# A change to a kernel

A Trainium2 kernel in Tile for eight cores. Each change is traced through the code before it is run; then its result is given, and at the end why.

## The inputs

From the reference program:

~~~python
kernel_name = 'mk_adaln_d1_jaxref_r4_a59ed6'
~~~

The reference program's inputs, by name, type and shape, before any split over the cores:

~~~text
L0_attn_x: bfloat16 [1, 2048, 1024]
L0_attn_A_log: bfloat16 [1024, 16]
L0_attn_D: bfloat16 [1024]
L0_attn_x_proj_w: bfloat16 [64, 1024]
L0_attn_dt_proj_w: bfloat16 [1024, 32]
L0_attn_dt_proj_b: bfloat16 [1024]
L0_ffn_gate_w: bfloat16 [2752, 1024]
L0_ffn_up_w: bfloat16 [2752, 1024]
L0_ffn_down_w: bfloat16 [1024, 2752]
L0_ffn_gate_a: bfloat16 [16, 1024]
L0_ffn_gate_b: bfloat16 [2752, 16]
L0_ffn_up_a: bfloat16 [16, 1024]
L0_ffn_up_b: bfloat16 [2752, 16]
L0_ffn_down_a: bfloat16 [16, 2752]
L0_ffn_down_b: bfloat16 [1024, 16]
L0_c: bfloat16 [1, 1024]
L0_wmod: bfloat16 [1024, 6144]
~~~

## The kernel

This version passes the check below. Parts that the changes do not touch are left out, as marked.

~~~python
import concourse.bass as bass
import concourse.tile as tile
from concourse import mybir
from concourse.masks import make_identity
BF = mybir.dt.bfloat16
F32 = mybir.dt.float32
ALU = mybir.AluOpType
ACT = mybir.ActivationFunctionType
AX = mybir.AxisListType
GROUPS = [list(range(8))]
MESH = ("core_a", "core_b", "hbm")
D = 1024
NT = 2048
NS = 16
HO = 344
HS = [128, 128, 88]
EPS = 1e-5
CHUNKS = [256, 256, 384, 384, 512, 256]
DVE_HC = (6, 7, 14, 15)
DVE_HC0 = (0, 1, 2, 3, 6, 7, 8, 9, 12, 13, 14, 15)
def input_shard_spec():
    return {
# ... lines 23 to 34 left out
def kernel(tc, ins, outs):
# ... lines 36 to 40 left out
    cst = tc.tile_pool(name="cst", bufs=1)
    scn = tc.tile_pool(name="scn", bufs=2)
    psp = tc.tile_pool(name="psp", bufs=1, space=bass.MemoryType.PSUM)
    ffe = tc.tile_pool(name="ffe", bufs=1)
    with cst as cst, scn as scn, psp as psp, ffe as ffe:
        ident = cst.tile([128, 128], BF, name="ident")
        onec = cst.tile([128, 1], BF, name="onec")
        mhalf = cst.tile([128, 1], F32, name="mhalf")
        hn = cst.tile([128, NS, 512], BF, name="hn")
        hTo = cst.tile([128, NT], BF, name="hTo")
        xTo = cst.tile([128, 8, 256], BF, name="xTo")
        dt = cst.tile([128, NT], F32, name="dt")
        Aneg = cst.tile([128, NS], F32, name="Aneg")
        dtb = cst.tile([128, 1], F32, name="dtb")
        gao = cst.tile([128, 1], F32, name="gao")
        cbo = cst.tile([128, 1], F32, name="cbo")
        BT = cst.tile([128, 16, NS], BF, name="BT")
        dgD = cst.tile([128, 128], BF, name="dgD")
        gT = cst.tile([128, 8, HO], BF, name="gT")
        uT = cst.tile([128, 8, HO], BF, name="uT")
        dT = cst.tile([128, 3, D], BF, name="dT")
        wb = cst.tile([2, 2, HO], BF, name="wb")
        bc_dram = nc.dram_tensor("bc_dram", [16, 8, 256], BF)
        pro_cm = tc.tile_pool(name="pro", bufs=1)
        pro = pro_cm.__enter__()
        ms_cm = tc.manual_schedule()
        ms_cm.__enter__()
        xn = pro.tile([128, 2, D], BF, name="xn")
        cT = pro.tile([128, 8], BF, name="cT")
        al = pro.tile([128, NS], BF, name="al")
        wm = pro.tile([128, 8, 256], BF, name="wm")
        wx = pro.tile([64, D], BF, name="wx")
        dd = pro.tile([128, 1], BF, name="dd")
        dw = pro.tile([128, 32], BF, name="dw")
        db_ = pro.tile([128, 1], BF, name="db_")
# ... lines 76 to 85 left out
        p["gub"] = pro.tile([128, 2, 3, 112], BF, name="gub")
        nc.gpsimd.memset(p["gub"][:], 0.0)
        for nm in ("gate", "up"):
            t = pro.tile([128, 3, D], BF, name="raw_" + nm)
            nc.gpsimd.memset(t[64:128, 2, :], 0.0)
            p["raw"].append(t)
        def raw_load(j):
            nm = ("gate", "up")[j]
            t = p["raw"][j]
            src = ins[f"L0_ffn_{nm}_w"]
            if j == 1:
                nc.vector.memset(t[0:1, :, 0:1], 0.0)
            for h in range(3):
                if j == 0 and h == 1:
                    return
                nc.sync.dma_start(out=t[:HS[h], h], in_=src[128 * h:128 * h + HS[h], :])
        def raw_rest():
            t = p["raw"][0]
            src = ins["L0_ffn_gate_w"]
            nc.vector.memset(t[0:1, 1:3, 0:1], 0.0)
            for h in range(1, 3):
                nc.sync.dma_start(out=t[:HS[h], h], in_=src[128 * h:128 * h + HS[h], :])
        def lora_load(j):
            nm = ("gate", "up")[j]
            src = ins[f"L0_ffn_{nm}_b"]
            nc.sync.dma_start(out=p["gub"][:, j, 0:2, 96:112], in_=src[0:256, :].rearrange("(k p) r -> p k r", p=128))
            nc.sync.dma_start(out=p["gub"][0:88, j, 2, 96:112], in_=src[256:344, :])
            nc.sync.dma_start(out=p["raw"][j][96:112, 2, :], in_=ins[f"L0_ffn_{nm}_a"][:, :])
        lora_load(0)
        wg = pro.tile([128, 4, 8, 128], BF, name="wg")
# ... lines 116 to 121 left out
        warm = cst.tile([128, 512], BF, name="warm")
        nc.vector.memset(warm[:], 0.0)
        junk = psp.tile([128, 512], F32, name="junk", tag="z", bufs=1)
        def spin(n):
            for _ in range(n):
                nc.tensor.matmul(junk[:], warm[:, 0:128], warm[:], start=True, stop=True, skip_group_check=True)
        spin(10)
        def lora_t():
            for j in range(2):
                nc.gpsimd.tensor_copy(p["gub"][0:88, j, 2, 0:88], ident[0:88, 0:88])
            tail = p["tail"] = pro.tile([112, 2, HO], BF, name="tail")
            bp = psp.tile([112, 2, 3, 128], BF, name="bpp", tag="sm")
            for j in range(2):
                for k in range(3):
                    m = HS[k]
                    nc.tensor.transpose(bp[:, j, k, :m], p["gub"][:m, j, k, :], ident[:m, :m])
            for j in range(2):
                nc.scalar.copy(tail[:, j, :], bp[:, j].rearrange("p k t -> p (k t)")[:, :HO])
        def w_in(j, k):
            wp = psp.tile([128, 512], F32, name="wp", tag="gu", bufs=3)
            r = p["raw"][j]
            d = slice(128 * k, 128 * k + 128)
            nc.tensor.matmul(wp[:, :HO], r[0:112, 2, d], p["tail"][:, j, :], start=True, stop=False, skip_group_check=True)
            for h in range(2):
                nc.tensor.matmul(wp[:, 128 * h:128 * h + 128], r[:, h, d], ident[:], start=False, stop=(h == 1), skip_group_check=True)
            p["w", j, k] = wp
        def w_in2(j, k, eng="A"):
            o, i = (gT, uT)[j][:, k, :], p["w", j, k][:, :HO]
            if j:
                (nc.scalar.copy if eng == "A" else nc.vector.tensor_copy)(o, i)
            elif eng == "A":
                nc.scalar.mul(o, i, 0.5)
            else:
                nc.vector.tensor_scalar(o, i, 0.5, None, ALU.mult)
        xh = pro.tile([128, 2, D], BF, name="xh")
        xhT = pro.tile([128, 8, 256], BF, name="xhT", tag="xT")
        th = pro.tile([128, 8], F32, name="th")
        sc = pro.tile([128, 8], BF, name="sc")
        epst = pro.tile([128, 1], F32, name="epst")
        sqd = pro.tile([128, 1], F32, name="sqd")
# ... lines 162 to 166 left out
        mv = pro.tile([128, 2, 2], F32, name="mv")
        rs = pro.tile([128, 2], F32, name="rs")
        for a in range(2):
            st = pro.tile([128, 2, 6], F32, name="st", tag="st", bufs=2)
# ... lines 171 to 179 left out
        wxT = pro.tile([128, 8, 64], BF, name="wxT")
        wxp = psp.tile([128, 8, 64], BF, name="wxp", tag="gu", bufs=3)
# ... lines 182 to 184 left out
        hps = [psp.tile([128, 4, 2, 128], BF, name="hp", tag="gu", bufs=3) for _ in range(2)]
        mp = psp.tile([128, 2], F32, name="mp", tag="sm")
# ... lines 187 to 193 left out
        ms = pro.tile([128, 2], F32, name="ms")
        nc.vector.tensor_copy(ms[:], mp[:])
        raw_rest()
        mg = pro.tile([128, 8, 2], F32, name="mg")
# ... lines 198 to 207 left out
        dwp = psp.tile([32, 128], BF, name="dwp", tag="gu", bufs=3)
        nc.tensor.transpose(dwp[:], dw[:], ident[:])
        dwT = pro.tile([32, 128], BF, name="dwT")
# ... lines 211 to 213 left out
        ca1 = pro.tile([128, 8], F32, name="ca1")
        sab = pro.tile([128, 8], BF, name="sab")
        nc.vector.tensor_copy(sab[:], mall[:, 0:8])
        nc.vector.tensor_scalar(ca1[:], mall[:, 8:16], 1.0, None, ALU.add)
        wxs = pro.tile([128, 8, 64], BF, name="wxs")
# ... lines 219 to 221 left out
        xb = psp.tile([64, 1], F32, name="xb", tag="sm")
        for k in range(8):
            nc.tensor.matmul(xb[:], wxT[:, k, :], sab[:, k:k + 1], start=(k == 0), stop=(k == 7))
        xpp = psp.tile([64, 256], F32, name="xpp", tag="gu", bufs=3)
        for k in range(8):
            nc.tensor.matmul(xpp[:], wxs[:, k, :], xhT[:, k, :], start=(k == 0), stop=(k == 7))
        xbs = pro.tile([64, 1], F32, name="xbs")
        nc.vector.tensor_copy(xbs[:], xb[:])
        xps = pro.tile([64, 256], BF, name="xps")
        nc.vector.tensor_scalar(xps[:], xpp[:], xbs[:], None, ALU.add)
        raw_load(1)
        spw = pro.tile([128, 1], F32, name="spw")
        nc.scalar.activation(spw[0:64, :], xbs[:], ACT.Softplus)
        xhTo = pro.tile([128, 8, 256], BF, name="xhTo")
        xpd = pro.tile([48, 8, 256], BF, name="xpd")
# ... lines 237 to 245 left out
        gp_ = psp.tile([128, 1], F32, name="gap", tag="sm")
# ... lines 247 to 252 left out
        def clamp(dst, src, n, half):
            sg = pro.tile([128, 8], F32, name="sg", tag="sg", bufs=2)
            nc.vector.tensor_scalar(sg[:, :n], src, 0.0, None, ALU.is_ge)
            nc.vector.tensor_scalar(sg[:, :n], sg[:, :n], 2.0 * half, -1.0 * half, ALU.mult, ALU.add)
            ng = pro.tile([128, 8], F32, name="ng", tag="ng", bufs=2)
            nc.vector.tensor_scalar(ng[:, :n], src, -1.0, 0.25, ALU.mult, ALU.max)
            nc.vector.tensor_tensor(dst, src, ng[:, :n], ALU.max)
            nc.vector.tensor_tensor(dst, dst, sg[:, :n], ALU.mult)
        T0 = [sum(CHUNKS[:c]) for c in range(len(CHUNKS))]
        us, uts = {}, {}
        def make_u(c):
            t0, T = T0[c], CHUNKS[c]
            u = scn.tile([128, 512], BF, name="u", tag="u")
            nc.vector.scalar_tensor_tensor(u[:, :T], dt[:, t0:t0 + T], gao[:], hTo[:, t0:t0 + T], ALU.mult, ALU.mult)
            us[c] = u
        def make_ut(c):
            nb = CHUNKS[c] // 128
            utp = psp.tile([128, 4, 128], BF, name="utp", tag="sm")
            for b in range(nb):
                nc.tensor.transpose(utp[:, b, :], us[c][:, 128 * b:128 * b + 128], ident[:])
            ut = scn.tile([128, 4, 128], BF, name="ut", tag="ut")
            (nc.scalar.copy if c else nc.vector.tensor_copy)(ut[:, :nb], utp[:, :nb])
            uts[c] = ut
        gas = pro.tile([128, 1], F32, name="gas")
        nc.vector.tensor_copy(gas[:], gp_[:])
        clamp(gao[:], gas[:], 1, 1.0)
        gaD = pro.tile([128, 1], F32, name="gaD")
        nc.vector.tensor_tensor(gaD[:], gao[:], dd[:], ALU.mult)
        nc.vector.tensor_scalar(dgD[:], ident[:], gaD[:], None, ALU.mult)
        sao = pro.tile([128, 2], F32, name="sao")
# ... lines 283 to 285 left out
        def modulate(q):
            nc.vector.tensor_scalar(hTo[:, 512 * q:512 * q + 512], xf[:, 512 * q:512 * q + 512], sao[:, 1:2], sao[:, 0:1], ALU.mult, ALU.add)
        modulate(0)
        xd = xpd[:].rearrange("p r t -> p (r t)")
        dps = [psp.tile([128, 512], F32, name="dp", tag=t_, bufs=3) for t_ in ("b", "b", "b", "gu")]
# ... lines 291 to 294 left out
        for q in range(2):
            btp = psp.tile([128, 8, NS], BF, name="btp", tag="gu", bufs=3)
# ... lines 297 to 306 left out
        xTp = pro.tile([128, 8, 256], BF, name="xTp", tag="xT")
        xps_ = {}
        def x_tr(k2):
            hp = psp.tile([128, 2, 2, 128], BF, name="hp2", tag="gu", bufs=3)
            for k in range(2):
                for a in range(2):
                    nc.tensor.transpose(hp[:, k, a, :], xn[:, a, 256 * k2 + 128 * k:256 * k2 + 128 * k + 128], ident[:])
            xps_[k2] = hp
        def x_ev(k2, eng):
            (nc.scalar.copy if eng == "A" else nc.vector.tensor_copy)(xTp[:, 2 * k2:2 * k2 + 2, :], xps_[k2][:].rearrange("p k a t -> p k (a t)"))
        def x_exchange():
            with tc.collective(replica_groups=GROUPS, shared_outs=[xTo[:]], sems=1, stream="a") as cc:
                inc = cc.remote_dma_broadcast_einops(xTo[:], xTp[:], remote_sem=cc.sems[0], rearrange="R p S f -> S p R f")
                cc.wait_inc(cc.sems[0], inc, acquire=[xTo[:]])
        bcv = bc_dram[:].rearrange("k r t -> k (r t)")
        NCH = len(CHUNKS)
        T0 = [sum(CHUNKS[:c]) for c in range(NCH)]
        state = {"ffn": None, "mm": False}
        dgs, cts, ans, hcs, zs = {}, {}, {}, {}, {}
        def load_c(c, q):
            t0, T = T0[c], CHUNKS[c]
            ct = scn.tile([128, 4, 512], BF, name="Ct", tag="Ct", bufs=4)
            nc.sync.dma_start(out=ct[:, :, :T], in_=bcv[4 * q:4 * q + 4, t0:t0 + T].rearrange("n t -> () n t").to_broadcast([128, 4, T]))
            cts[c, q] = ct
        def make_dg0(q):
            for b in range(CHUNKS[0] // 128):
                if q == 0:
                    dgs[0, b] = scn.tile([128, NS, 128], BF, name="db", tag="db", bufs=8)
                nc.gpsimd.affine_select(out=dgs[0, b][:, 4 * q:4 * q + 4, :], in_=BT[:, b, 4 * q:4 * q + 4].rearrange("p n -> p n ()").to_broadcast([128, 4, 128]), pattern=[[0, 4], [-1, 128]], base=0, channel_multiplier=1, compare_op=ALU.is_equal, fill=0.0)
        def make_dg(c, b):
            db = scn.tile([128, NS, 128], BF, name="db", tag="db", bufs=8)
            nc.gpsimd.affine_select(out=db[:], in_=BT[:, T0[c] // 128 + b, :].rearrange("p n -> p n ()").to_broadcast([128, NS, 128]), pattern=[[0, NS], [-1, 128]], base=0, channel_multiplier=1, compare_op=ALU.is_equal, fill=0.0)
            dgs[c, b] = db
        def exp_(c, n):
            t0, T = T0[c], CHUNKS[c]
            an = scn.tile([128, 512], F32, name="an", tag="an", bufs=7)
            nc.scalar.activation(an[:, :T], dt[:, t0:t0 + T], ACT.Exp, scale=Aneg[:, n:n + 1])
            ans[c, n] = an
        bps = {}
        def mul_b(c, n):
            T = CHUNKS[c]
            nb = T // 128
            bp = psp.tile([128, 512], F32, name="bp", tag="b", bufs=3)
            for _ in range(muls[c, n].fill):
                nc.tensor.matmul(bp[:, :T], ident[:], warm[:, :T], start=True, stop=True, skip_group_check=True)
            for b in range(nb):
                nc.tensor.matmul(bp[:, 128 * b:128 * b + 128], uts[c][:, b, :], dgs[c, b][:, n, :], start=True, stop=True, skip_group_check=True)
            bps[c, n] = bp
        def scan_(c, n):
            T = CHUNKS[c]
            init = hn[:, n, CHUNKS[c - 1] - 1:CHUNKS[c - 1]] if c else 0.0
            nc.vector.tensor_tensor_scan(hn[:, n, :T], ans[c, n][:, :T], bps[c, n][:, :T], init, ALU.mult, ALU.add)
        def mul_c(c, n):
            T = CHUNKS[c]
            hc = scn.tile([128, 512], BF, name="hc", tag="hc", bufs=6)
            nc.gpsimd.tensor_tensor(hc[:, :T], hn[:, n, :T], cts[c, n // 4][:, n % 4, :T], ALU.mult)
            hcs[c, n] = hc[:, :T]
        def mul_c2(c, n):
            T = CHUNKS[c]
            ct = cts[c, n // 4]
            hc = scn.tile([128, 2, 512], BF, name="hcv", tag="hcv", bufs=2)
            nc.vector.tensor_tensor(hc[:, :, :T], hn[:, n:n + 2, :T], ct[:, n % 4:n % 4 + 2, :T], ALU.mult)
            hcs[c, n], hcs[c, n + 1] = hc[:, 0, :T], hc[:, 1, :T]
        zcnt = {}
        def sum_z(c, n):
            t0, T = T0[c], CHUNKS[c]
            k = zcnt.get(c, 0)
            zcnt[c] = k + 1
            if k == 0:
                zs[c] = psp.tile([128, 512], F32, name="z", tag="z", bufs=1)
            nc.tensor.matmul(zs[c][:, :T], ident[:], hcs[c, n], start=(k == 0), stop=False, skip_group_check=True)
        def end_z(c):
            t0, T = T0[c], CHUNKS[c]
            nc.tensor.matmul(zs[c][:, :T], dgD[:], hTo[:, t0:t0 + T], start=False, stop=False, skip_group_check=True)
            nc.tensor.matmul(zs[c][:, :T], ident[:], xTo[:].rearrange("p r t -> p (r t)")[:, t0:t0 + T], start=False, stop=True, skip_group_check=True)
        def open_ffn():
            pro_cm.__exit__(None, None, None)
            ffn_cm = tc.tile_pool(name="ffn", bufs=1, reuse_waits="tile")
            state["cm"], state["ffn"] = ffn_cm, ffn_cm.__enter__()
            state["hid"] = [state["ffn"].tile([128, 384], BF, name=f"hid{i}") for i in range(2)]
            state["nh"] = 0
            for h_ in state["hid"]:
                nc.gpsimd.memset(h_[:, HO:384], 0.0)
        def load_wg(j):
            nc.gpsimd.memset(wg[0:1, j, 0, 0:1], 0.0)
            nc.sync.dma_start(out=wg[:, j], in_=wmod[:, bass.ds(pid * 128 + 2048 + 1024 * j, 128)].rearrange("(p k) c -> p k c", p=128))
        def load_down(q):
            if q == 0:
                p["rawd"] = pro.tile([128, 8, HO], BF, name="rawd")
            rawd = p["rawd"]
            nc.gpsimd.memset(rawd[0:1, 4 * q, 0:1], 0.0)
            nc.sync.dma_start(out=rawd[:, 4 * q:4 * q + 4], in_=ins["L0_ffn_down_w"][512 * q:512 * q + 512, :].rearrange("(k p) h -> p k h", p=128))
        def load_lora():
            lda = p["lda"] = pro.tile([16, HO], BF, name="lda")
            nc.gpsimd.memset(lda[0:1, 0:1], 0.0)
            nc.sync.dma_start(out=lda[:], in_=ins["L0_ffn_down_a"][:, :])
            ldb = p["ldb"] = pro.tile([128, 8, 16], BF, name="ldb")
            nc.sync.dma_start(out=ldb[:], in_=ins["L0_ffn_down_b"][:, :].rearrange("(k p) r -> p k r", p=128))
        def late_mod():
            lp = psp.tile([128, 3], F32, name="lp", tag="sm")
            for j in range(3):
                for k in range(8):
                    nc.tensor.matmul(lp[:, j:j + 1], wg[:, j + 1, k, :], sc[:, k:k + 1], start=(k == 0), stop=(k == 7))
            p["lp"] = lp
        def late_mod2():
            lms = pro.tile([128, 3], F32, name="lms")
            nc.vector.tensor_copy(lms[:], p["lp"][:])
            nc.vector.tensor_scalar(cbo[:], lms[:, 1:2], 1.0, None, ALU.add)
            l3 = p["l3"] = pro.tile([128, 3], F32, name="l3")
            nc.vector.tensor_copy(l3[:, 0:1], lms[:, 0:1])
            nc.vector.tensor_scalar(l3[:, 1:2], cbo[:], -1.0, None, ALU.mult)
            clamp(l3[:, 2:3], lms[:, 2:3], 1, 1.0)
        def late_mod2b():
            gba = p["gba"] = pro.tile([128, 8, 3], F32, name="gba")
            with tc.collective(replica_groups=GROUPS, shared_outs=[gba[:]], sems=1, stream="c") as cc:
                inc = cc.remote_dma_broadcast_einops(gba[:], p["l3"][:], remote_sem=cc.sems[0], repeat="R p f -> S p R f")
                cc.wait_inc(cc.sems[0], inc, acquire=[gba[:]])
        def late_mod3():
            sw = p["sw"] = pro.tile([128, 8, 2], BF, name="sw")
            nc.vector.tensor_copy(sw[:], p["gba"][:, :, 0:2])
            dgb = p["dgb"] = pro.tile([128, 8, 128], BF, name="dgb")
            for k in range(8):
                nc.vector.tensor_scalar(dgb[:, k, :], ident[:], p["gba"][:, k, 2:3], None, ALU.mult)
        def late_w(j):
            wp = psp.tile([2, 512], F32, name="wbp", tag="gu", bufs=3)
            for k in range(8):
                nc.tensor.matmul(wp[:, :HO], p["sw"][:, k, :], (gT, uT)[j][:, k, :], start=(k == 0), stop=(k == 7), skip_group_check=True)
            p["wb", j] = wp
        def late_w2(j):
            nc.scalar.copy(wb[:, j, :], p["wb", j][:, :HO])
        def late_mod4():
            dgb = p["dgb"]
            p["dbT"] = pro.tile([16, 8, 128], BF, name="dbT")
            p["dbp"] = {}
            for q in range(2):
                dbp = p["dbp"][q] = psp.tile([16, 4, 128], F32, name="dbp", tag="gu", bufs=3)
                for k in range(4):
                    nc.tensor.matmul(dbp[:, k, :], p["ldb"][:, 4 * q + k, :], dgb[:, 4 * q + k, :], start=True, stop=True, skip_group_check=True)
        def late_mod5():
            for q in range(2):
                dbT, dbp = p["dbT"], p["dbp"][q]
                nc.scalar.copy(dbT[:, 4 * q:4 * q + 4, :], dbp[:])
        def w_out(h, q):
            m = HS[h]
            wp = psp.tile([128, 512], F32, name="wp2", tag="gu", bufs=3)
            nc.tensor.matmul(wp[:m, :], p["lda"][:, 128 * h:128 * h + m], p["dbT"][:, 4 * q:4 * q + 4, :].rearrange("p k t -> p (k t)"), start=True, stop=False, skip_group_check=True)
            for k in range(4):
                nc.tensor.matmul(wp[:m, 128 * k:128 * k + 128], p["rawd"][:, 4 * q + k, 128 * h:128 * h + m], p["dgb"][:, 4 * q + k, :], start=False, stop=(k == 3), skip_group_check=True)
            p["wd", h, q] = wp
        def w_out2(h, q, eng):
            m = HS[h]
            (nc.scalar.copy if eng == "A" else nc.vector.tensor_copy)(dT[:m, h, 512 * q:512 * q + 512], p["wd", h, q][:m, :])
        tasks = []
        XLAT = 0.2
        class Task:
            def __init__(self, eng, dur, fn, deps=(), alloc=(), uses=(), lat=0.0, pri=5.0, key=0.0):
                self.engs = eng if isinstance(eng, dict) else {eng: dur}
                self.fn, self.deps, self.alloc = fn, [d for d in deps if d is not None], list(alloc)
                self.uses = [(self, t_) for t_ in alloc] + list(uses)
                self.lat, self.pri, self.key = lat, pri, key
                self.end, self.eng, self.gone = None, None, False
                self.start = 0.0
                self.id = len(tasks)
                tasks.append(self)
        BUFS = {"Ct": 4, "db": 8, "an": 7, "hc": 6, "hcv": 2, "b": 3, "z": 1, "sm": 1, "gu": 3, "u": 2, "ut": 2, "x1": 3, "sq": 1,
                "ss": 2, "sg": 2, "h2": 2, "rn": 3, "sd": 2, "sT": 3, "hidT": 2, "ha": 2, "tn": 2, "uu": 2, "hid": 2, "pt": 3, "ro": 2, "sr": 2}
        def coll(fn, deps, dur, alloc=(), uses=(), key=0.0, rs=False):
            a = Task("P", 0.7, fn, deps, alloc=alloc, uses=uses, pri=0.0, key=key)
            a.coll = True
            return Task("Y" if rs else "X", dur, None, [a], uses=[(a, t_) for t_ in alloc] + list(uses), lat=1.8, key=key)
        cl = [[Task("X", 1.46 * CHUNKS[c] / 512 + 0.1, lambda c=c, q=q: load_c(c, q), alloc=["Ct"], lat=2.0, pri=1.0, key=c * 16 + 4 * q) for q in range(4)] for c in range(1)]
        ll = [Task("X", 1.46, lambda j=j: load_wg(j), lat=2.0, pri=2.0, key=j) for j in range(1, 4)]
        ll2 = [Task("X", 0.5, load_lora, lat=2.0, pri=2.0, key=4)]
        ll3 = [Task("X", 1.05, lambda q=q: load_down(q), lat=2.0, pri=2.0, key=5 + q) for q in range(2)]
        xe = []
        for k2 in range(4):
            a = Task("T", 0.26, lambda k2=k2: x_tr(k2), alloc=["gu"], pri=1.5, key=k2)
            xe.append(Task({"A": 0.48, "V": 0.6}, 0, lambda eng, k2=k2: x_ev(k2, eng), [a], uses=[(a, "gu")], pri=3.0, key=k2))
        xex = coll(x_exchange, xe, 1.5)
# ... lines 486 to 505 left out
        scans, muls, expt, hct, zt, zend, sqt = {}, {}, {}, {}, {}, {}, {}
# ... lines 507 to 510 left out
        def db_use(c):
            nb = CHUNKS[c] // 128
            return [(dgt[0, 0], "db")] * nb if c == 0 else [(dgt[c, b], "db") for b in range(nb)]
        def plan_scan(c):
            T = CHUNKS[c]
            f, nb = T / 512, T // 128
            K = 16.0 * c
# ... lines 518 to 524 left out
            for n in range(NS):
                k = K + n
                expt[c, n] = Task("A", 0.2 + 0.41 * f, lambda c=c, n=n: exp_(c, n), alloc=["an"], pri=4.0, key=k)
                dd_ = [utt.get(c)] + ([dgt[0, n // 4]] if c == 0 else [dgt[c, b] for b in range(nb)])
                muls[c, n] = Task("T", 0.27 * f, lambda c=c, n=n: mul_b(c, n), dd_, alloc=["b"], uses=([(utt[c], "ut")] if c else []) + db_use(c), pri=0.0, key=k)
                muls[c, n].mb = 0.27 * f
                scans[c, n] = Task("V", (1.18 if c else 1.12) * f + 0.03, lambda c=c, n=n: scan_(c, n), [expt[c, n], muls[c, n]] + ([hct[c - 1, n]] if c else []) + ([scans[c, n - 1]] if n else []), uses=[(expt[c, n], "an"), (muls[c, n], "b")], pri=2.5, key=k)
            for n in range(NS):
                hct[c, n] = Task("P", 1.06 * f + 0.05, lambda c=c, n=n: mul_c(c, n), [scans[c, 15 if n == 14 else n], cl[c][n // 4]], alloc=["hc"], uses=[(cl[c][n // 4], "Ct")], pri=2.0, key=K + n + 0.5)
                zt[c, n] = Task("T", 0.26 * f, lambda c=c, n=n: sum_z(c, n), [hct[c, n]], uses=[(hct[c, n], "hc")], pri=1.0, key=K + n)
                zt[c, n].z = c
            for n in range(0, NS, 2):
                pairs[hct[c, n].id] = pairs[hct[c, n + 1].id] = (c, n)
            zend[c] = Task("T", 0.53 * f, lambda c=c: end_z(c), [zt[c, n] for n in range(NS)] + [xex], pri=1.0, key=K + 16)
        def make_ut_a(c):
            nb = CHUNKS[c] // 128
            utp = psp.tile([128, 4, 128], BF, name="utp", tag="sm")
            for b in range(nb):
                nc.tensor.transpose(utp[:, b, :], us[c][:, 128 * b:128 * b + 128], ident[:])
            uts[c] = utp
        def make_ut_b(c):
            nb = CHUNKS[c] // 128
            ut = scn.tile([128, 4, 128], BF, name="ut", tag="ut")
            nc.scalar.copy(ut[:, :nb], uts[c][:, :nb])
            uts[c] = ut
        def plan_ffn(c):
            T = CHUNKS[c]
# ... lines 552 to 555 left out
            K = 1000.0 * c
            dt_ = "b" if c >= NCH - 2 else "gu"
            def stats():
                x1 = ffe.tile([128, 512], BF, name="x1", tag="x1", bufs=3)
                nc.scalar.copy(x1[:, :T], zs[c][:, :T])
                v["x1"] = x1
            def stats0():
                sq = ffe.tile([128, 512], BF, name="sq", tag="sq", bufs=1)
                nc.scalar.activation(sq[:, :T], zs[c][:, :T], ACT.Square)
                v["sq"] = sq
            def scale():
                h2 = ffe.tile([128, 512], BF, name="h2", tag="h2", bufs=2)
                nc.scalar.activation(h2[:, :T], zs[c][:, :T], ACT.Copy, scale=cbo[:])
                v["h2"] = h2
            def stats1():
                x1, sq = v["x1"], v["sq"]
                sp = psp.tile([128, 4, 2], F32, name="sp", tag="sm")
                for b in range(nb):
                    nc.tensor.matmul(sp[:, b, 0:1], x1[:, 128 * b:128 * b + 128], onec[:], start=True, stop=True, skip_group_check=True)
                    nc.tensor.matmul(sp[:, b, 1:2], sq[:, 128 * b:128 * b + 128], onec[:], start=True, stop=True, skip_group_check=True)
                v["sp"] = sp
            def stats2(eng):
                ss = ffe.tile([128, 4, 2], F32, name="ss", tag="ss", bufs=2)
                (nc.scalar.copy if eng == "A" else nc.vector.tensor_copy)(ss[:, :nb], v["sp"][:, :nb])
                v["ss"] = ss
            def stats3():
                ss = v["ss"]
                sg = ffe.tile([128, 64], F32, name="sg", tag="sg", bufs=2)
                sg = sg[:, :16 * nb].rearrange("p (r b f) -> p r b f", r=8, b=nb)
                with tc.collective(replica_groups=GROUPS, shared_outs=[sg], sems=1, stream="s") as cc:
                    inc = cc.remote_dma_broadcast_einops(sg, ss[:, :nb], remote_sem=cc.sems[0], repeat="R p b f -> S p R b f")
                    cc.wait_inc(cc.sems[0], inc, acquire=[sg])
                v["sg"] = sg
            def norm1():
                sr = ffe.tile([128, 4, 2], F32, name="sr", tag="sr", bufs=2)
                nc.vector.tensor_reduce(sr[:, :nb], v["sg"].rearrange("p r b f -> p b f r"), AX.X, ALU.add)
                m2 = ffe.tile([128, 4], F32, name="m2", tag="m2", bufs=2)
                nc.vector.tensor_tensor(m2[:, :nb], sr[:, :nb, 0], sr[:, :nb, 0], ALU.mult)
                nc.vector.scalar_tensor_tensor(m2[:, :nb], sr[:, :nb, 1], EPS, m2[:, :nb], ALU.add, ALU.subtract)
                v["sr"], v["m2"] = sr, m2
            def pow1():
                rn = ffe.tile([128, 2, 4], F32, name="rn", tag="rn", bufs=3)
                nc.gpsimd.tensor_tensor(rn[:, 0, :nb], v["m2"][:, :nb], mhalf[:].to_broadcast([128, nb]), ALU.pow)
                v["rn"] = rn
            def norm2():
                rn = v["rn"]
                sd = ffe.tile([128, 4, 2], BF, name="sd", tag="sd", bufs=2)
                nc.vector.tensor_tensor(sd[:, :nb, 0], v["m2"][:, :nb], rn[:, 0, :nb], ALU.mult)
                nc.vector.tensor_copy(sd[:, :nb, 1], v["sr"][:, :nb, 0])
                nc.vector.tensor_tensor(rn[:, 1, :nb], rn[:, 0, :nb], rn[:, 0, :nb], ALU.mult)
                v["sd"] = sd
            def norm3():
                sp = psp.tile([2, 4, 128], F32, name="sdp", tag="sm")
                for b in range(nb):
                    nc.tensor.matmul(sp[:, b, :], v["sd"][:, b, :], ident[:], start=True, stop=True, skip_group_check=True)
                v["sdp"] = sp
            def norm4(eng):
                sT = ffe.tile([2, 4, 128], BF, name="sT", tag="sT", bufs=3)
                (nc.scalar.copy if eng == "A" else nc.vector.tensor_copy)(sT[:, :nb], v["sdp"][:, :nb])
                v["sT"] = sT
            def gather():
                if c == 0:
                    open_ffn()
                ffn = state["ffn"]
                ha = ffn.tile([128, 8 * 512], BF, name="ha", tag="ha", bufs=2)
                ha = ha[:, :8 * T].rearrange("p (r t) -> p r t", r=8)
                with tc.collective(replica_groups=GROUPS, shared_outs=[ha], sems=1, stream="h") as cc:
                    inc = cc.remote_dma_broadcast_einops(ha, v["h2"][:, :T], remote_sem=cc.sems[0], repeat="R p f -> S p R f")
                    cc.wait_inc(cc.sems[0], inc, acquire=[ha])
                v["ha"] = ha
            def mm(b, j):
                ps = v[j, b] = psp.tile([128, 512], F32, name="gu", tag="gu", bufs=3)
                W = (gT, uT)[j]
                for k in range(8):
                    nc.tensor.matmul(ps[:, :HO], v["ha"][:, k, 128 * b:128 * b + 128], W[:, k, :], start=(k == 0), stop=False, skip_group_check=True)
            def mm2(b, j):
                nc.tensor.matmul(v[j, b][:, :HO], v["sT"][:, b, :], wb[:, j, :], start=False, stop=True, skip_group_check=True)
            def act_g(b):
                tn = state["ffn"].tile([128, HO], BF, name="tn", tag="tn", bufs=2)
                nc.scalar.activation(tn[:], v[0, b][:, :HO], ACT.Tanh, scale=v["rn"][:, 0, b:b + 1])
                v["t", b] = tn
            def act_g2(b):
                tn = v["t", b]
                nc.vector.scalar_tensor_tensor(tn[:], tn[:], 1.0, v[0, b][:, :HO], ALU.add, ALU.mult)
            def act_u(b):
                uu = state["ffn"].tile([128, HO], BF, name="uu", tag="uu", bufs=2)
                nc.scalar.activation(uu[:], v[1, b][:, :HO], ACT.Copy, scale=v["rn"][:, 1, b:b + 1])
                v["uu", b] = uu
            def act_u2(b):
                v["hid", b] = state["hid"][state["nh"] % 2]
                state["nh"] += 1
                nc.vector.tensor_tensor(v["hid", b][:, :HO], v["t", b][:], v["uu", b][:], ALU.mult)
            def hid_t(b):
                hp = psp.tile([128, 3, 128], BF, name="hidp", tag="gu", bufs=3)
                for k3 in range(3):
                    nc.tensor.transpose(hp[:, k3, :], v["hid", b][:, 128 * k3:128 * k3 + 128], ident[:])
                v["hp", b] = hp
            def hid_e(b, eng):
                hT = state["ffn"].tile([128, 3, 128], BF, name="hidT", tag="hidT", bufs=2)
                (nc.scalar.copy if eng == "A" else nc.vector.tensor_copy)(hT[:], v["hp", b][:])
                v["hT", b] = hT
            def down(b, hh):
                ffn = state["ffn"]
                if "pt" not in v:
                    v["pt"] = ffn.tile([128, 4, D], BF, name="pt", tag="pt", bufs=3)
                dp = psp.tile([128, 512], F32, name="dpp", tag=dt_, bufs=3)
                for k3 in range(3):
                    m = HS[k3]
                    nc.tensor.matmul(dp[:], v["hT", b][:m, k3, :], dT[:m, k3, 512 * hh:512 * hh + 512], start=(k3 == 0), stop=(k3 == 2))
                v["d", b, hh] = dp
            def evac(b, hh, eng):
                (nc.scalar.copy if eng == "A" else nc.vector.tensor_copy)(v["pt"][:, b, 512 * hh:512 * hh + 512], v["d", b, hh][:])
            def resid():
                xp_ = psp.tile([128, 4, 128], BF, name="xr", tag="gu", bufs=3)
                for b in range(nb):
                    nc.tensor.transpose(xp_[:, b, :], v["x1"][:, 128 * b:128 * b + 128], ident[:])
                v["xr"] = xp_
            def resid2():
                xp_ = v["xr"]
                own = v["pt"][:, :nb, bass.ds(pid * 128, 128)]
                nc.vector.tensor_tensor(own, own, xp_[:, :nb], ALU.add)
            def scatter():
                ffn = state["ffn"]
                pt = v["pt"][:, :nb]
                ro = ffn.tile([16, 4, D], BF, name="ro", tag="ro", bufs=2)
                ro = ro[:, :nb]
                with tc.collective(replica_groups=GROUPS, shared_outs=[ro], shared_ins=[pt], sems=1, stream="r") as cc:
                    inc = cc.remote_dma_broadcast_einops(ro, pt, remote_sem=cc.sems[0], reduce="R (S i) b f -> S i b f", op=ALU.add)
                    cc.wait_inc(cc.sems[0], inc, acquire=[ro], acquire_for_writing=[pt])
                v["ro"] = ro
            def spread():
                og = v["pt"][:, :nb]
                with tc.collective(replica_groups=GROUPS, shared_outs=[og], sems=1, stream="o") as cc:
                    inc = cc.remote_dma_broadcast_einops(og, v["ro"], remote_sem=cc.sems[0], repeat="R i b f -> S (R i) b f")
                    cc.wait_inc(cc.sems[0], inc, acquire=[og])
                v["og"] = og
            def store():
                nc.sync.dma_start(out=out[0, t0:t0 + T, :].rearrange("(b p) d -> p b d", p=128), in_=v["og"])
            def ffn_task(eng, dur, fn, deps=(), **kw):
                kw.setdefault("pri", 2.0)
                kw.setdefault("key", K + len(tasks) * 0.001)
                return Task(eng, dur, fn, deps, **kw)
            F = ffn_task
# ... lines 699 to 713 left out
            for b in range(nb):
# ... lines 715 to 724 left out
                ht = F("T", 0.21, lambda b=b: hid_t(b), [vu], alloc=["gu"], uses=[(vu, "hid")], pri=1.9)
                he = F({"A": 0.4, "V": 0.45}, 0, lambda eng, b=b: hid_e(b, eng), [ht], alloc=["hidT"], uses=[(ht, "gu")], pri=1.0)
                for hh in range(2):
                    d = F("T", 0.79, lambda b=b, hh=hh: down(b, hh), [he] + wout, alloc=[dt_] + (["pt"] if dn is None else []), uses=[(he, "hidT")] + ([(dn, "pt")] if dn else []), pri=1.95)
                    dn = dn or d
                    ev.append(F({"A": 0.48, "V": 0.62}, 0, lambda eng, b=b, hh=hh: evac(b, hh, eng), [d], uses=[(d, dt_), (dn, "pt")], pri=1.0))
            rt = F("T", 0.1 * nb, resid, [a0] + [e_.deps[0] for e_ in ev], alloc=["gu"], uses=[(a0, "x1")])
            rv = F("V", 0.6 * f + 0.1, resid2, [rt] + ev, uses=[(rt, "gu"), (dn, "pt")], pri=0.5)
            sc_ = coll(scatter, [rv], 5.9 * f, alloc=["ro"], uses=[(dn, "pt")], key=K, rs=True)
            sp_ = coll(spread, [sc_], 2.9 * f, uses=[(dn, "pt"), (sc_.deps[0], "ro")], key=K)
            st_ = F("X", 2.9 * f, store, [sp_], uses=[(dn, "pt")], lat=2.0)
        zfree = {}
        for c in range(NCH):
            plan_scan(c)
        for c in range(NCH):
            plan_ffn(c)
        users = {}
        for t in tasks:
            for u_ in set((a.id, tg) for a, tg in t.uses):
                users.setdefault(u_, []).append(t)
        slots = {}
        free = {"T": 0.0, "V": 1.3, "A": 0.0, "P": -1.2, "X": -2.0, "Y": 0.0}
        expn = [0, 0]
        pe = [(-3.0, 0.0)]
        def tile_free(u_):
            e = 0.0
            for t in users[u_]:
                if t.gone:
                    continue
                if t.end is None:
                    return None
                e = max(e, t.end + t.lat)
            return e
        def ready(t):
            r = -9.0
            for d in t.deps:
                if d.end is None:
                    return None
                r = max(r, d.end + d.lat)
            if getattr(t, "z", None) is not None and t.z > 0 and not any(zt[t.z, n].end is not None for n in range(NS)):
                for a in zfree[t.z - 1]:
                    if a.end is None:
                        return None
                    r = max(r, a.end)
            need = {}
            for tg in t.alloc:
                need[tg] = need.get(tg, 0) + 1
            for tg, k in need.items():
                h = slots.setdefault(tg, [])
                for i in range(k):
                    j = len(h) + i - BUFS[tg]
                    if j >= 0:
                        e = tile_free(h[j])
                        if e is None:
                            return None
                        r = max(r, e)
            if getattr(t, "coll", False):
                r = max(r, free["X"] - 0.6)
            return r + XLAT
        def prio(t, eng):
            if eng == "A" and t.pri == 4.0:
                return (-1.0 if expn[0] - expn[1] < 3 else 3.5, t.key)
            return (t.pri, t.key)
        first_exp = expt[0, 0]
        order = []
        pend = list(tasks)
        while pend:
# ... lines 792 to 800 left out
            backlog = sum(list(t.engs.values())[0] for r, t in cand.get("P", []) if r <= free["P"] + 0.3)
            behind = backlog + max(0.0, free["P"] - free["V"]) > 2.4
            for r, t in cand.get("P", []):
                    if t.id in pairs and not t.gone and (behind or pairs[t.id][1] == 14):
                        c, n = pairs[t.id]
                        x_, y_ = hct[c, n], hct[c, n + 1]
                        if t is x_ and x_.end is None and y_.end is None and all(scans[c, n + i].end is not None for i in range(2)):
                            h = slots.setdefault("hcv", [])
                            e = 0.0 if len(h) < 2 else tile_free(h[len(h) - 2])
                            if e is not None:
                                cand.setdefault("V", []).append((max(r, scans[c, n + 1].end, e), ("pair", c, n)))
            for eng, lst in cand.items():
                fr = free[eng]
                s0 = min(max(fr, r) for r, t in lst)
                near = [(r, t) for r, t in lst if max(fr, r) <= s0 + 0.02]
                near.sort(key=lambda e: (2.4, 0) if isinstance(e[1], tuple) else prio(e[1], eng))
                if best is None or s0 < best[0]:
                    best = (s0, eng, near[0][1])
            s0, eng, t = best
            if isinstance(t, tuple):
                _, c, n = t
                x_, y_ = hct[c, n], hct[c, n + 1]
                t = Task("V", 0.55 * CHUNKS[c] / 512 + 0.06, lambda c=c, n=n: mul_c2(c, n), [scans[c, n], scans[c, n + 1]], alloc=["hcv"], uses=x_.uses[1:])
                users.setdefault((t.id, "hcv"), []).extend([t, zt[c, n], zt[c, n + 1]])
                users[cl[c][n // 4].id, "Ct"].append(t)
                for o in (x_, y_):
                    o.gone = True
                    o.end = s0 + 0.55 * CHUNKS[c] / 512 + 0.06
                    pend.remove(o)
            else:
                pend.remove(t)
            dur = t.engs[eng]
            if t is first_exp:
                dur += 1.3
            if eng == "T":
                mb = getattr(t, "mb", 0.0)
                if mb:
                    busy = sum(max(0.0, e_ - max(b_, s0 - 3.4)) for b_, e_ in pe[-40:])
                    t.fill = max(1 if t.key < 16 else 0, min(3, int((2.2 - busy) / mb + 0.5)))
                    dur += t.fill * mb
                pe.append((s0, s0 + dur))
# ... lines 842 to 850 left out
        order.sort(key=lambda t: (t.start, t.id))
# ... lines 852 to 861 left out
~~~

## The check

Each version is built for the chip and then run in the instruction-level simulator with its race detector on. The run must end, and the outputs must be finite and agree with the reference within bounds. A version can fail by a data race, a semaphore race, a deadlock, NaN or inf, wrong values, a read of memory that it has not written, or a refusal by the build. The simulator fills memory that was never written with NaN and refuses most reads of bytes that still belong to an earlier tile. Tile gives a tile its slot at its first write; tiles of one tag take their slots in the order in which the code first writes them, while other ready work may be reordered; a deadlock over slots is found when the kernel is built. The race detector takes semaphore waits and drains, with what follows from them, as order. Queue order serves between TensorE's matmuls and transposes, except in the row-tile case below; on another engine it does not order a compute instruction's write after an earlier compute instruction's read, whatever the distance. It also counts as data races, when nothing orders them, two engines on one PSUM bank and 32-partition quadrant, reads included; two matmuls from different row tiles of one tiling mode into one bank and quadrant; and two Pool instructions in which different Q7 cores both read or both write the same 16 partitions, the cores being counted from each operand's start partition. A wait on an engine's compute instruction covers its earlier compute instructions. Most reads of SBUF or PSUM bytes last written under another tensor's name are refused, padding included.

## Change 1, to the kernel above

~~~diff
--- before.py
+++ after.py
@@ -15,6 +15,8 @@
 HO = 344
 HS = [128, 128, 88]
 EPS = 1e-5
+HQ = 5
+FOLD = (0, 1, 2, 3, 4, 5)
 CHUNKS = [256, 256, 384, 384, 512, 256]
 DVE_HC = (6, 7, 14, 15)
 DVE_HC0 = (0, 1, 2, 3, 6, 7, 8, 9, 12, 13, 14, 15)
@@ -356,17 +358,20 @@
             T = CHUNKS[c]
             init = hn[:, n, CHUNKS[c - 1] - 1:CHUNKS[c - 1]] if c else 0.0
             nc.vector.tensor_tensor_scan(hn[:, n, :T], ans[c, n][:, :T], bps[c, n][:, :T], init, ALU.mult, ALU.add)
+        def quad(c, n):
+            if (c, n // 4) not in hcs:
+                hq = scn.tile([128, 2048], BF, name="hq", tag="hq", bufs=HQ)
+                hcs[c, n // 4] = hq[:, :4 * CHUNKS[c]].rearrange("p (n t) -> p n t", n=4)
+            return hcs[c, n // 4]
+        def fold(c, q):
+            nc.gpsimd.dma_start(out=hcs[c, 0].rearrange("p n t -> p (n t)"), in_=hcs[c, q].rearrange("p n t -> p (n t)"), accum_op=ALU.add)
         def mul_c(c, n):
             T = CHUNKS[c]
-            hc = scn.tile([128, 512], BF, name="hc", tag="hc", bufs=6)
-            nc.gpsimd.tensor_tensor(hc[:, :T], hn[:, n, :T], cts[c, n // 4][:, n % 4, :T], ALU.mult)
-            hcs[c, n] = hc[:, :T]
+            nc.gpsimd.tensor_tensor(quad(c, n)[:, n % 4, :], hn[:, n, :T], cts[c, n // 4][:, n % 4, :T], ALU.mult)
         def mul_c2(c, n):
             T = CHUNKS[c]
             ct = cts[c, n // 4]
-            hc = scn.tile([128, 2, 512], BF, name="hcv", tag="hcv", bufs=2)
-            nc.vector.tensor_tensor(hc[:, :, :T], hn[:, n:n + 2, :T], ct[:, n % 4:n % 4 + 2, :T], ALU.mult)
-            hcs[c, n], hcs[c, n + 1] = hc[:, 0, :T], hc[:, 1, :T]
+            nc.vector.tensor_tensor(quad(c, n)[:, n % 4:n % 4 + 2, :], hn[:, n:n + 2, :T], ct[:, n % 4:n % 4 + 2, :T], ALU.mult)
         zcnt = {}
         def sum_z(c, n):
             t0, T = T0[c], CHUNKS[c]
@@ -374,7 +379,7 @@
             zcnt[c] = k + 1
             if k == 0:
                 zs[c] = psp.tile([128, 512], F32, name="z", tag="z", bufs=1)
-            nc.tensor.matmul(zs[c][:, :T], ident[:], hcs[c, n], start=(k == 0), stop=False, skip_group_check=True)
+            nc.tensor.matmul(zs[c][:, :T], ident[:], hcs[c, n // 4][:, n % 4, :], start=(k == 0), stop=False, skip_group_check=True)
         def end_z(c):
             t0, T = T0[c], CHUNKS[c]
             nc.tensor.matmul(zs[c][:, :T], dgD[:], hTo[:, t0:t0 + T], start=False, stop=False, skip_group_check=True)
@@ -468,8 +473,8 @@
                 self.start = 0.0
                 self.id = len(tasks)
                 tasks.append(self)
-        BUFS = {"Ct": 4, "db": 8, "an": 7, "hc": 6, "hcv": 2, "b": 3, "z": 1, "sm": 1, "gu": 3, "u": 2, "ut": 2, "x1": 3, "sq": 1,
-                "ss": 2, "sg": 2, "h2": 2, "rn": 3, "sd": 2, "sT": 3, "hidT": 2, "ha": 2, "tn": 2, "uu": 2, "hid": 2, "pt": 3, "ro": 2, "sr": 2}
+        BUFS = {"Ct": 4, "db": 8, "an": 7, "hq": HQ, "b": 3, "z": 1, "sm": 1, "gu": 3, "u": 2, "ut": 2, "x1": 3, "sq": 1,
+                "ss": 2, "sg": 2, "h2": 2, "rn": 3, "sd": 2, "sT": 3, "hidT": 2, "ha": 2, "tn": 2, "uu": 2, "hid": 2, "pt": 3, "ro": 1, "rol": 1, "sr": 2}
         def coll(fn, deps, dur, alloc=(), uses=(), key=0.0, rs=False):
             a = Task("P", 0.7, fn, deps, alloc=alloc, uses=uses, pri=0.0, key=key)
             a.coll = True
@@ -530,12 +535,25 @@
                 muls[c, n].mb = 0.27 * f
                 scans[c, n] = Task("V", (1.18 if c else 1.12) * f + 0.03, lambda c=c, n=n: scan_(c, n), [expt[c, n], muls[c, n]] + ([hct[c - 1, n]] if c else []) + ([scans[c, n - 1]] if n else []), uses=[(expt[c, n], "an"), (muls[c, n], "b")], pri=2.5, key=k)
             for n in range(NS):
-                hct[c, n] = Task("P", 1.06 * f + 0.05, lambda c=c, n=n: mul_c(c, n), [scans[c, 15 if n == 14 else n], cl[c][n // 4]], alloc=["hc"], uses=[(cl[c][n // 4], "Ct")], pri=2.0, key=K + n + 0.5)
-                zt[c, n] = Task("T", 0.26 * f, lambda c=c, n=n: sum_z(c, n), [hct[c, n]], uses=[(hct[c, n], "hc")], pri=1.0, key=K + n)
+                hct[c, n] = Task("P", 1.06 * f + 0.05, lambda c=c, n=n: mul_c(c, n), [scans[c, 15 if n == 14 else n], cl[c][n // 4]], uses=[(cl[c][n // 4], "Ct")], pri=2.0, key=K + n + 0.5)
+                hct[c, n].quad = (c, n // 4)
+            for n in range(NS):
+                hct[c, n].uses.append((hct[c, n // 4 * 4], "hq"))
+            fo = None
+            for q in (1, 2) if c in FOLD else ():
+                fp = Task("P", 0.55, lambda c=c, q=q: fold(c, q), [hct[c, n] for n in range(4 * q + 4)] + [fo], pri=1.0, key=K + 4 * q + 3.7)
+                fo = Task("X", 1.46 * f, None, [fp], lat=2.0, key=K)
+                for g in (0, q):
+                    fp.uses.append((hct[c, 4 * g], "hq"))
+                    fo.uses.append((hct[c, 4 * g], "hq"))
+            for n in range(NS):
+                if c in FOLD and 4 <= n < 12:
+                    continue
+                zt[c, n] = Task("T", 0.26 * f, lambda c=c, n=n: sum_z(c, n), [fo if n < 4 and fo else hct[c, n]], uses=[(hct[c, n // 4 * 4], "hq")], pri=1.0, key=K + n)
                 zt[c, n].z = c
             for n in range(0, NS, 2):
                 pairs[hct[c, n].id] = pairs[hct[c, n + 1].id] = (c, n)
-            zend[c] = Task("T", 0.53 * f, lambda c=c: end_z(c), [zt[c, n] for n in range(NS)] + [xex], pri=1.0, key=K + 16)
+            zend[c] = Task("T", 0.53 * f, lambda c=c: end_z(c), [zt[c, n] for n in range(NS) if (c, n) in zt] + [xex], pri=1.0, key=K + 16)
         def make_ut_a(c):
             nb = CHUNKS[c] // 128
             utp = psp.tile([128, 4, 128], BF, name="utp", tag="sm")
@@ -554,6 +572,7 @@
             f = T / 512
             v = {}
             K = 1000.0 * c
+            rot = "ro" if c < NCH - 1 else "rol"
             dt_ = "b" if c >= NCH - 2 else "gu"
             def stats():
                 x1 = ffe.tile([128, 512], BF, name="x1", tag="x1", bufs=3)
@@ -677,7 +696,7 @@
             def scatter():
                 ffn = state["ffn"]
                 pt = v["pt"][:, :nb]
-                ro = ffn.tile([16, 4, D], BF, name="ro", tag="ro", bufs=2)
+                ro = ffn.tile([16, 4 if c < NCH - 1 else nb, D], BF, name="ro", tag=rot, bufs=1)
                 ro = ro[:, :nb]
                 with tc.collective(replica_groups=GROUPS, shared_outs=[ro], shared_ins=[pt], sems=1, stream="r") as cc:
                     inc = cc.remote_dma_broadcast_einops(ro, pt, remote_sem=cc.sems[0], reduce="R (S i) b f -> S i b f", op=ALU.add)
@@ -730,8 +749,8 @@
                     ev.append(F({"A": 0.48, "V": 0.62}, 0, lambda eng, b=b, hh=hh: evac(b, hh, eng), [d], uses=[(d, dt_), (dn, "pt")], pri=1.0))
             rt = F("T", 0.1 * nb, resid, [a0] + [e_.deps[0] for e_ in ev], alloc=["gu"], uses=[(a0, "x1")])
             rv = F("V", 0.6 * f + 0.1, resid2, [rt] + ev, uses=[(rt, "gu"), (dn, "pt")], pri=0.5)
-            sc_ = coll(scatter, [rv], 5.9 * f, alloc=["ro"], uses=[(dn, "pt")], key=K, rs=True)
-            sp_ = coll(spread, [sc_], 2.9 * f, uses=[(dn, "pt"), (sc_.deps[0], "ro")], key=K)
+            sc_ = coll(scatter, [rv], 5.9 * f, alloc=[rot], uses=[(dn, "pt")], key=K, rs=True)
+            sp_ = coll(spread, [sc_], 2.9 * f, uses=[(dn, "pt"), (sc_.deps[0], rot)], key=K)
             st_ = F("X", 2.9 * f, store, [sp_], uses=[(dn, "pt")], lat=2.0)
         zfree = {}
         for c in range(NCH):
@@ -755,13 +774,17 @@
                     return None
                 e = max(e, t.end + t.lat)
             return e
+        qdone = set()
+        def hq_free():
+            h = slots.setdefault("hq", [])
+            return 0.0 if len(h) < HQ else tile_free(h[len(h) - HQ])
         def ready(t):
             r = -9.0
             for d in t.deps:
                 if d.end is None:
                     return None
                 r = max(r, d.end + d.lat)
-            if getattr(t, "z", None) is not None and t.z > 0 and not any(zt[t.z, n].end is not None for n in range(NS)):
+            if getattr(t, "z", None) is not None and t.z > 0 and not any(zt[t.z, n].end is not None for n in range(NS) if (t.z, n) in zt):
                 for a in zfree[t.z - 1]:
                     if a.end is None:
                         return None
@@ -778,6 +801,12 @@
                         if e is None:
                             return None
                         r = max(r, e)
+            q = getattr(t, "quad", None)
+            if q and q not in qdone:
+                e = hq_free()
+                if e is None:
+                    return None
+                r = max(r, e)
             if getattr(t, "coll", False):
                 r = max(r, free["X"] - 0.6)
             return r + XLAT
@@ -805,8 +834,7 @@
                         c, n = pairs[t.id]
                         x_, y_ = hct[c, n], hct[c, n + 1]
                         if t is x_ and x_.end is None and y_.end is None and all(scans[c, n + i].end is not None for i in range(2)):
-                            h = slots.setdefault("hcv", [])
-                            e = 0.0 if len(h) < 2 else tile_free(h[len(h) - 2])
+                            e = 0.0 if (c, n // 4) in qdone else hq_free()
                             if e is not None:
                                 cand.setdefault("V", []).append((max(r, scans[c, n + 1].end, e), ("pair", c, n)))
             for eng, lst in cand.items():
@@ -820,8 +848,9 @@
             if isinstance(t, tuple):
                 _, c, n = t
                 x_, y_ = hct[c, n], hct[c, n + 1]
-                t = Task("V", 0.55 * CHUNKS[c] / 512 + 0.06, lambda c=c, n=n: mul_c2(c, n), [scans[c, n], scans[c, n + 1]], alloc=["hcv"], uses=x_.uses[1:])
-                users.setdefault((t.id, "hcv"), []).extend([t, zt[c, n], zt[c, n + 1]])
+                t = Task("V", 0.55 * CHUNKS[c] / 512 + 0.06, lambda c=c, n=n: mul_c2(c, n), [scans[c, n], scans[c, n + 1]], uses=x_.uses)
+                t.quad = x_.quad
+                users[hct[c, n // 4 * 4].id, "hq"].append(t)
                 users[cl[c][n // 4].id, "Ct"].append(t)
                 for o in (x_, y_):
                     o.gone = True
@@ -830,6 +859,10 @@
             else:
                 pend.remove(t)
             dur = t.engs[eng]
+            q = getattr(t, "quad", None)
+            if q and q not in qdone:
+                qdone.add(q)
+                slots.setdefault("hq", []).append((hct[q[0], 4 * q[1]].id, "hq"))
             if t is first_exp:
                 dur += 1.3
             if eng == "T":
~~~

### Trace

1. The diff, hunk by hunk.
 - Constants `HQ = 5` and `FOLD` (all six chunks) are new.
 - `quad` allocates `hq` [128, 2048] BF, tag "hq", 5 slots, one tile per (c, n // 4). `fold` is an accumulating Pool DMA from quad q into quad 0. `mul_c` and `mul_c2` write into the quad; tags hc and hcv go.
 - `sum_z` reads `hcs[c, n // 4][:, n % 4, :]`.
 - `BUFS` gets hq, ro 1 and rol 1.
 - `plan_scan` attaches quad uses, adds fold tasks for q = 1 and 2, drops `zt` for n = 4..11, and filters `zend`.
 - `rot` names the scatter tag. `ro` has one buffer, with a smaller `rol` for the last chunk.
 - The planner gets `qdone`, `hq_free`, the filter in `ready`, the pair branch and the slot bookkeeping.

2. Quad contents. For c = 0, T = 256, `hq[:, :1024]` is viewed as [128, 4, 256]. n = 0 writes columns 0..255, n = 3 writes 768..1023. A pair (n even) writes n % 4 and n % 4 + 1, so 0,1 or 2,3, always inside one quad. For c = 4, T = 512, the whole 2048 columns are used. Does a fold read unwritten bytes? Its deps are `[hct[c, n] for n in range(4 * q + 4)]`: n = 0..7 for q = 1 and 0..11 for q = 2, so both source and destination quads are fully written. The tail beyond 4T is never read.

3. Sum. Is any term lost or doubled? After both folds quad 0 holds quads 0+1+2. `zt` exists for n = 0..3 and 12..15. The four n < 4 matmuls wait on the last `fo`; n ≥ 12 wait on `hct`. The total over n is the same 16 terms. `start=(k == 0)` follows call order through `zcnt`, so a first call with n = 12 still overwrites all T columns. The extra bf16 roundings are two per element; that is small beside the bf16 products already there.

4. Fold races. Two accumulates on one destination need a wait on full completion; the Trainium skill says a write landing between the read and the write of an accumulate is lost. Both folds name `hcs[c, 0]` through tiles, so Tile's write-after-write tracking puts the first fold's completion before the second. The fold also reads what Vector or Pool wrote, and TensorE reads what the fold wrote; these are tracked dependencies in program order. Program order holds since `fp` is planned after the end of each `hct` it depends on, and `zt` for n < 4 after `fo` plus its latency. Source and destination are separate slots. Accumulation is issued from `nc.gpsimd`, the engine that the skill assigns it to. At T = 512 a row is 2048 elements, exactly the inline accumulate unit's stated maximum. Whether the builder objects to bf16 accumulation in a DMA is not shown.

5. Slots. Quads run (0,0),(0,1),(0,2),(0,3),(1,0); the planner then holds (1,1) until the slot of (0,0) is free. That slot is released by `zt[0, 0..3]`, which wait on folds of chunk 0, needing muls 0..11 of chunk 0 only. The planner holds (1,2) for (0,1), released by the first fold. No dependence runs back to (1,1). For c ≥ 1, `zt` also waits for the z bank through `zfree`, whose readers are chunk c - 1 evacuations; no later quad is among them. `slots["hq"]` is appended when a quad's first writer is chosen, and that writer is also the one allocating in `quad`. A cycle is not found here.

6. Planner keys. `zt` lacks (c, 4..11); the printed uses are filtered by `if (c, n) in zt`. The pair branch touches `hct`, `users` keys that exist, and `x_.uses`, which now has no entry made from `alloc`. `Task` drops None deps, so `[fo]` with None is fine. Lines of `plan_scan` and the planner's tail are left out and are not guessed at.

7. `ro`. With one buffer, scatter c + 1 must follow spread c's read; `tile_free` holds it until the "Y" or "X" end of users on `rot`, and the collective declares `shared_outs=[ro]`. For c = 5, nb = 2, `rol` is [16, 2, 1024], and `ro[:, :nb]` fits. No cycle: spread c depends only on scatter c.

8. Space, bytes per partition. Limit: 224 − 16 KiB, about 212992, by the skill's size table.
 - cst: hn 16384, hTo 4096, xTo 4096, dt 8192, gT and uT 11008, dT 6144, wb 1376, warm 1024, BT 512, ident and dgD 512, Aneg 64: 53408.
 - scn: u 2048, ut 2048, Ct 16384, db 32768, an 14336, hq 5 × 4096 = 20480: 88064 (hc and hcv took 10240 before).
 - ffe: x1 3072, sq 1024, h2 2048, sT 3072, sg 512, small ones 288: 10016.
 - These give 151488, leaving 61504 for the larger of pro and ffn.

9. ffn: hid 1536, ha 16384, tn 1376, uu 1376, hidT 1536, pt 24576, ro 8192, rol 4096: 59072. It fits by 2432. With two `ro` slots it would have been 63168 and over, which explains the `rot` edit.

10. Does pro fit too? It coexists with cst, scn and ffe until `open_ffn` closes it. xn, wm, xh, tag xT, xhTo and xpd at 4096 each: 24576. wx 2048, gub 1344, two raw tiles 12288, wg 8192, wxT and wxs 2048, tail 1376, xps 512, rawd 5504, lda 688, ldb 256, dgb 2048, dbT 2048: 62928. dwT 256 and dozens of small tiles add several hundred more. Each has its own tag in a bufs=1 pool, so they sum. The two `raw_` tiles have different names and so their own tags too, and cannot share a slot.

11. Check of that sum against the old code: 53408 + 77824 + 10016 + about 63700 = about 204900, inside 212992; so the earlier version fits. Now 151488 + 62928 = 214416 before small tiles, at least 1,400 over. The ffn trim does not help, as pro is the larger of the two. The open point is whether the usable limit is exactly 208 KiB; the table says about 208.

12. Weighing. Data order, sums and slots close: the riskiest access is the second fold into `hcs[c, 0]`, closed by Tile's dependency on the first. The space total is the fault met first, at build time and on every schedule: the pro phase is expected not to fit beside the 20 KiB of `hq`. A build objection to the bf16 accumulate would fall under the same heading. The forecast is a refusal by the build, with doubt about the exact limit.

Verdict before the run: the build refuses it (chance of passing: 36 in 100).

### Result

The version was refused by the build.

~~~text
ValueError: Not enough space for pool "pro" with 62.84375 kb per partition, max_allocated=0 in MemoryType.SB. There was 59.6875 kb per partition left
Pool allocated at kernel.py:75
~~~

## Trying a fix

Step 11 found it: pro, the larger of the two pools, misses by 62.84375 − 59.6875 = 3.15625 KiB. `HQ = 5` gives scn 20 KiB of `hq`; a fourth slot is enough for one chunk, and dropping the fifth frees 4 KiB without touching any lifetime in pro.

~~~diff
--- before.py
+++ after.py
@@ -16,5 +16,5 @@
 HS = [128, 128, 88]
 EPS = 1e-5
-HQ = 5
+HQ = 4
 FOLD = (0, 1, 2, 3, 4, 5)
 CHUNKS = [256, 256, 384, 384, 512, 256]
~~~

The space left becomes 63.6875 KiB, so pro fits with 0.84375 to spare, and ffn, about 57.7, fits too. In the planner, which reads the same `HQ`, quad (1,0) now waits for (0,0), whose folds need only products 0..11 of chunk 0, so no cycle over slots appears. The untested risk is what the build refusal hid: the bf16 accumulating DMA at 2048 elements, its rounding, and the left-out planner lines. That keeps the odds moderate. Chance of passing: 66 in 100.

The patched version passed the check.

The run confirms that `HQ = 4` lets the pools fit and that the simulator accepts the folds on four slots; the patched version was not run on a chip. The patch cures the overflow. It gives up the fifth slot, so quad (1,0) can no longer be filled while all of chunk 0's quads are held. Seven `db` slots instead of eight would free the same 4096 bytes, which no run tested.

## Why change 1 failed

Pools open at the same time add up per partition, and `scn` is still open while `pro` is allocated. The rule comes from the message; the Trainium skill's size table, with about 208 KiB usable per partition, agrees. Before the change `hc` and `hcv` took 10240 bytes where `hq` takes 20480, and that smaller total left `pro` 7008 bytes to spare.

On a chip. The build refuses this version, so no program exists and nothing reaches a chip.

The trace in hindsight. The forecast was right. Steps 8, 10 and 11 decided it: the growth of `hq`, the sum of `pro`, and `pro` rather than `ffn` as the larger pool.

Some figures are loose, though none of them turns the forecast. Step 10 says that each small tile has its own tag in a bufs=1 pool, but `st`, `sg` and `ng` are given `bufs=2`. Its "several hundred more" is too low: step 11's about 63700 for `pro` is 652 under the 64352 bytes that the build counted. Step 8's remainder of 61504 is 384 above the 61120 that the build had left, so step 9's spare of 2432 for `ffn` is at most 2048. Of those 384 bytes, `onec`, `mhalf`, `dtb`, `gao` and `cbo` (18 bytes in all) were not in step 8's list; padding and left-out lines may hold the rest.

The build and the simulator accept the bf16 accumulating DMA and the folds, which settles the doubt of step 4 for the check. The patched version has four slots, so step 5's order with five was never run.

To carry over. When a change adds bytes to a pool that stays open, by larger tiles or by more slots, add the growth to every pool phase opened beside it, here `pro` as well as `ffn`, against about 208 KiB per partition. Trimming a pool that opens only after the fullest phase closes frees nothing for that phase.
